# Phase-major x layout: ScalarE splits each input sample into phases before VectorE makes the hi/lo parts, with sample loads issued one slot earlier

A Trainium2 kernel in raw Bass, reviewed for correctness before it was run.

## The reference

~~~python
import numpy as np
import jax
import jax.numpy as jnp
def _softmax(x, axis=-1):
    return jax.nn.softmax(x, axis=axis)
def _gelu(x):
    return jax.nn.gelu(x, approximate=True)
def _silu(x):
    return jax.nn.silu(x)
def _sigmoid(x):
    return jax.nn.sigmoid(x)
def _layernorm(x, axis=-1, eps=1e-05):
    m = jnp.mean(x, axis=axis, keepdims=True)
    v = jnp.var(x, axis=axis, keepdims=True)
    return (x - m) / jnp.sqrt(v + eps)
def _scatter_add(tgt, idx, src, axis=0):
    return tgt.at[idx].add(src)
def _segment_sum(src, seg, n):
    return jax.ops.segment_sum(src, seg, n)
kernel_name = 'mk_cond_resid_d2_seqx_r2_8d22db'
def setup_inputs(seed: int=0):
    np.random.seed(seed)
    _w = jnp.asarray
    def _rec_inputs():
        import jax
        import jax.numpy as jnp
        _rk = jax.random.key(seed)
        x = -0.000125 + 0.9999 * jax.random.normal(jax.random.fold_in(_rk, 1), (64, 128, 2048), jnp.float32)
        _lenS = 128 - jax.random.randint(jax.random.fold_in(_rk, 7), (64,), 0, max(1, 128 // 4) + 1, jnp.int32)
        _lenS2 = 128 - jax.random.randint(jax.random.fold_in(_rk, 8), (64,), 0, max(1, 128 // 4) + 1, jnp.int32)
        cond_128 = 0.0061147 + 1.02565 * jax.random.normal(jax.random.fold_in(_rk, 11), (64, 128), jnp.float32)
        fside_S_0 = -0.022604 + 0.987366 * jax.random.normal(jax.random.fold_in(_rk, 12), (128,), jnp.float32)
        return (x, cond_128, fside_S_0)
    x, cond_128, fside_S_0 = _rec_inputs()
    def _L0_cond_setup():
        import jax, jax.numpy as jnp
        import numpy as np
        from jax import lax
        N, C_IN, L = (32, 128, 2048)
        C_OUT, K, GROUPS = (128, 9, 4)
        C_DIM, PAD, STRIDE = (128, 4, 1)
        key = jax.random.key(seed)
        k1, k2, k3, k4, k5 = jax.random.split(key, 5)
        x = jax.random.normal(k1, (N, C_IN, L), dtype=jnp.float32)
        c = jax.random.normal(k2, (N, C_DIM), dtype=jnp.float32)
        weight = jax.random.normal(k3, (C_OUT, C_IN // GROUPS, K), dtype=jnp.float32)
        c_weight = jax.random.normal(k4, (C_OUT, C_DIM), dtype=jnp.float32)
        bias = jax.random.normal(k5, (C_OUT,), dtype=jnp.float32)
        return {'x': x, 'c': c, 'weight': weight, 'c_weight': c_weight, 'bias': bias}
    _L0_cond_all = _L0_cond_setup()
    _L0_cond_in = {k: v for k, v in _L0_cond_all.items() if k in ('weight', 'c_weight')}
    del _L0_cond_all
    def _L1_cond_setup():
        import jax, jax.numpy as jnp
        import numpy as np
        K = 8
        T = 1.0
        D_EMBD = 128
        IN_C = 128
        OUT_C = 128
        BS = 32
        H = 2048
        HID = 128
        key = jax.random.key(seed)
        ks = jax.random.split(key, 10)
        s = lambda fan_in: 1.0 / np.sqrt(fan_in)
        return {'x': jax.random.normal(ks[0], (BS, IN_C, H), dtype=jnp.float32), 'embedding': jax.random.normal(ks[1], (BS, D_EMBD), dtype=jnp.float32), 'W0': jax.random.normal(ks[2], (D_EMBD, HID), dtype=jnp.float32) * s(D_EMBD), 'b0': jnp.zeros((HID,), dtype=jnp.float32), 'W1': jax.random.normal(ks[3], (HID, HID), dtype=jnp.float32) * s(HID), 'b1': jnp.zeros((HID,), dtype=jnp.float32), 'W2': jax.random.normal(ks[4], (HID, K), dtype=jnp.float32) * s(HID), 'b2': jnp.zeros((K,), dtype=jnp.float32), 'weight': jax.random.normal(ks[5], (K, OUT_C, IN_C, 1), dtype=jnp.float32) * s(IN_C), 'bias_k': jax.random.normal(ks[6], (K, OUT_C), dtype=jnp.float32) * 0.1}
    _L1_cond_all = _L1_cond_setup()
    _L1_cond_in = {k: v for k, v in _L1_cond_all.items() if k in ('W0', 'b0', 'W1', 'b1', 'W2', 'b2', 'weight', 'bias_k')}
    del _L1_cond_all
    return {'x': x, 'cond_128': cond_128, 'fside_S_0': fside_S_0, 'L0_cond_weight': _L0_cond_in['weight'], 'L0_cond_c_weight': _L0_cond_in['c_weight'], 'L1_cond_W0': _L1_cond_in['W0'], 'L1_cond_b0': _L1_cond_in['b0'], 'L1_cond_W1': _L1_cond_in['W1'], 'L1_cond_b1': _L1_cond_in['b1'], 'L1_cond_W2': _L1_cond_in['W2'], 'L1_cond_b2': _L1_cond_in['b2'], 'L1_cond_weight': _L1_cond_in['weight'], 'L1_cond_bias_k': _L1_cond_in['bias_k']}
def reference(x, cond_128, fside_S_0, L0_cond_weight, L0_cond_c_weight, L1_cond_W0, L1_cond_b0, L1_cond_W1, L1_cond_b1, L1_cond_W2, L1_cond_b2, L1_cond_weight, L1_cond_bias_k):
    import jax
    import jax.numpy as jnp
    def _L0_cond_ref(x, c, weight, c_weight, bias):
        import jax, jax.numpy as jnp
        import numpy as np
        from jax import lax
        N, C_IN, L = (32, 128, 2048)
        C_OUT, K, GROUPS = (128, 9, 4)
        C_DIM, PAD, STRIDE = (128, 4, 1)
        out = lax.conv_general_dilated(x, weight, window_strides=(STRIDE,), padding=[(PAD, PAD)], dimension_numbers=('NCH', 'OIH', 'NCH'), feature_group_count=GROUPS)
        ctx = jnp.einsum('nd,od->no', c, c_weight)
        out = out + ctx[:, :, None] + bias[None, :, None]
        return out
    def _L1_cond_ref(x, embedding, W0, b0, W1, b1, W2, b2, weight, bias_k):
        import jax, jax.numpy as jnp
        import numpy as np
        K = 8
        T = 1.0
        D_EMBD = 128
        IN_C = 128
        OUT_C = 128
        BS = 32
        H = 2048
        HID = 128
        h = jax.nn.gelu(embedding @ W0 + b0, approximate=False)
        h = jax.nn.gelu(h @ W1 + b1, approximate=False)
        att = jax.nn.softmax((h @ W2 + b2) / T, axis=-1)
        agg_w = jnp.einsum('bk,koi->boi', att, weight[..., 0])
        agg_b = att @ bias_k
        out = jnp.einsum('boi,bih->boh', agg_w, x) + agg_b[:, :, None]
        return out
    x = x + _L0_cond_ref(x, cond_128, L0_cond_weight, L0_cond_c_weight, fside_S_0)
    x = x + _L1_cond_ref(x, cond_128, L1_cond_W0, L1_cond_b0, L1_cond_W1, L1_cond_b1, L1_cond_W2, L1_cond_b2, L1_cond_weight, L1_cond_bias_k)
    return x
_drawn_inputs = setup_inputs
def setup_inputs(seed=0):
    import zlib
    import numpy as np
    out = dict(_drawn_inputs(seed))
    spreads = {'L1_cond_b0': (0.0, 0.627), 'L1_cond_b1': (0.0, 0.436), 'L1_cond_b2': (0.0, 0.348)}
    factors = {'L1_cond_bias_k': 33.446}
    for name, (base, spread) in spreads.items():
        noise = np.random.default_rng([zlib.crc32(name.encode()), seed]).standard_normal(out[name].shape)
        drawn = base * np.exp(spread * noise) if base else spread * noise
        out[name] = jnp.asarray(drawn.astype(out[name].dtype))
    for name, factor in factors.items():
        out[name] = (out[name] * factor).astype(out[name].dtype)
    return out
~~~

## The kernel before

This version passed the check below.

~~~python
from contextlib import ExitStack
import concourse.bass as bass
from concourse import mybir
F32 = mybir.dt.float32
F32R = mybir.dt.float32r
ALU = mybir.AluOpType
ACT = mybir.ActivationFunctionType
AX = mybir.AxisListType
P = 128
PH = 4
U = 4
Q = 32
DMA = 16
AHEAD = 3
LAG = 4
def after(sample, lag):
    n, k = sample
    return n + (k + lag) // U, (k + lag) % U
def number(sample):
    n, k = sample
    return n * U + k
def done(sample, each=1, lag=0):
    n, k = sample
    return n * (U * each) + (k + 1 + lag) * each
def buf(sample):
    return sample[1] % 2
def uses(sample):
    n, k = sample
    return n * (U // 2) + k // 2
def at_least(eng, sem, value):
    if isinstance(value, int) and value <= 0:
        return
    eng.wait_ge(sem, value)
def cond_resid_kernel(nc, x, cond, bias, conv_w, ctx_w, w0, b0, w1, b1, w2, b2, mix_w, mix_b, out):
    NS, C, T = x.shape
    CG, K = conv_w.shape[1:]
    G = C // CG
    NK = mix_b.shape[0]
    N = T // PH
    M = K + PH - 1
    ROUNDS = NS // U
    PC = NK + 1
    CONV, MIX = 3 * M, 3 * G
    STEPS = CONV + MIX
    assert C == P and CG == Q and G == PH and N == 512 and K == 2 * PH + 1 and NS % U == 0
    assert NK * NS == 512 and LAG * (G - 1) < MIX + 1
    with ExitStack() as stack:
        def sb(name, shape, dt=F32):
            return stack.enter_context(nc.sbuf_tensor(name, shape, dt))
        def sem(name):
            return stack.enter_context(nc.semaphore(name))
        def two(make, name, *args):
            return [make(f"{name}{k}", *args) for k in range(2)]
        x_in = two(sb, "x_in", [P, T])
        x_hi = two(sb, "x_hi", [P, 2, N + 2, 2], F32R)
        x_lo = two(sb, "x_lo", [P, 2, N + 2, 2], F32R)
        def x_inner(tile):
            return tile[:, :, 1:N + 1, :]
        def x_halo(tile):
            return tile[:, :, 0:N + 2:N + 1, :]
        def x_at(tile, rows, m):
            return tile[rows, m % PH // 2, m // PH:m // PH + N, m % 2]
        y_hi = two(sb, "y_hi", [P, G, N], F32R)
        y_lo = two(sb, "y_lo", [P, G, N], F32R)
        z_out = two(sb, "z_out", [P, T])
        par = [sb(f"par{k}", [P, PC]) for k in range(U)]
        mix_prod = sb("mix_prod", [P, NK, P])
        mix_sum_f = sb("mix_sum_f", [P, P])
        mix_f = sb("mix_f", [P, P])
        mix_parts = two(sb, "mix_parts", [P, 2, P], F32R)
        mix_rep = two(sb, "mix_rep", [P, G, 2, P], F32R)
        mix_dram = [nc.dram_tensor(f"mix_dram{k}", [P, 2, P], F32, kind="Internal").ap() for k in range(2)]
        cw_hi = sb("cw_hi", [P, M, P], F32R)
        cw_lo = sb("cw_lo", [P, M, P], F32R)
        cw_nat = sb("cw_nat", [P, CG, K])
        cw_rep = sb("cw_rep", [P, K, G, CG])
        wt_f = sb("wt_f", [P, K, Q])
        wt_hi = sb("wt_hi", [P, K, Q], F32R)
        wt_lo = sb("wt_lo", [P, K, Q], F32R)
        ctxw_nat = sb("ctxw_nat", [P, P])
        cond_nat = sb("cond_nat", [NS, P])
        cond_t = sb("cond_t", [P, NS])
        ctxw_t = sb("ctxw_t", [P, P])
        w0_sb = sb("w0_sb", [P, P])
        w1_sb = sb("w1_sb", [P, P])
        w2_sb = sb("w2_sb", [P, NK])
        b2_sb = sb("b2_sb", [1, NK])
        cols = sb("cols", [P, 3])
        mixb_sb = sb("mixb_sb", [NK, P])
        mixw_nat = sb("mixw_nat", [P, NK, P])
        mixw_t = sb("mixw_t", [P, NK, P])
        h1 = sb("h1", [P, NS])
        h2 = sb("h2", [P, NS])
        ident = sb("ident", [P, P])
        ones = sb("ones", [NS, P])
        logit = sb("logit", [NS, NK])
        top = sb("top", [NS, 1])
        ntop = sb("ntop", [NS, 1])
        expd = sb("expd", [NS, NK])
        total = sb("total", [NS, 1])
        inv = sb("inv", [NS, 1])
        att = sb("att", [NS, NK])
        mixb_t = sb("mixb_t", [P, NK])
        aggb_prod = sb("aggb_prod", [P, NS, NK])
        att_diag = sb("att_diag", [NS, NS, NK])
        ctx_c = sb("ctx_c", [P, NS])
        agg_b = sb("agg_b", [P, NS])
        table = sb("table", [P, NS, PC])
        ps = stack.enter_context(nc.psum_tensor("ps", [P, 8, 512], F32))
        y_ps = ps[:, 0:G, :]
        z_ps = ps[:, G:G + PH, :]
        wt_ps = ps[:, 0:3, :].rearrange("p b (k o) -> p (b k) o", k=4)
        weights_loaded = sem("weights_loaded")
        conv_w_loaded = sem("conv_w_loaded")
        ident_made = sem("ident_made")
        consts_made = sem("consts_made")
        cw_cleared = sem("cw_cleared")
        halos_cleared = sem("halos_cleared")
        taps_spread = sem("taps_spread")
        taps_turned = sem("taps_turned")
        wt_copied = sem("wt_copied")
        wt_split = sem("wt_split")
        cw_hi_placed = sem("cw_hi_placed")
        cw_lo_placed = sem("cw_lo_placed")
        cond_turned = sem("cond_turned")
        cond_copied = sem("cond_copied")
        mixw_turned = sem("mixw_turned")
        mixw_copied = sem("mixw_copied")
        mlp_mm = sem("mlp_mm")
        mlp_act = sem("mlp_act")
        soft = sem("soft")
        ctx_mm = sem("ctx_mm")
        ctx_made = sem("ctx_made")
        ctx_mix_mm = sem("ctx_mix_mm")
        att_mm = sem("att_mm")
        table_made = sem("table_made")
        x_loaded = two(sem, "x_loaded")
        x_hi_made = sem("x_hi_made")
        x_lo_made = sem("x_lo_made")
        y_ready = sem("y_ready")
        y_hi_made = sem("y_hi_made")
        y_lo_made = sem("y_lo_made")
        par_made = sem("par_made")
        prod_made = sem("prod_made")
        mix_sum = sem("mix_sum")
        mix_hi_made = sem("mix_hi_made")
        mix_made = sem("mix_made")
        mix_stored = two(sem, "mix_stored")
        mix_loaded = two(sem, "mix_loaded")
        z_ready = sem("z_ready")
        z_read = sem("z_read")
        z_stored = two(sem, "z_stored")
        def exists(sample):
            n, _ = sample
            return not isinstance(n, int) or 0 <= n < ROUNDS
        def is_sample(s, b):
            return isinstance(s[0], int) and number(s) == b
        def pipeline(eng, slot):
            last = ROUNDS - 1
            for k in range(U):
                slot((0, k))
            with eng.Fori(1, last) as n:
                for k in range(U):
                    slot((n, k))
            for s in range(U * last, NS + 2):
                slot((s // U, s % U))
        block = stack.enter_context(nc.Block())
        @block.sync
        def _(sp):
            def ahead(*values):
                for v in values:
                    if not isinstance(v, int):
                        sp.compute_val(v)
                return values
            def load(s):
                if not exists(s):
                    return
                b, taken = ahead(number(s), done(s, lag=-2))
                at_least(sp, x_lo_made, taken)
                sp.dma_start(x_in[buf(s)][:, :], x[b, :, :]).then_inc(x_loaded[buf(s)], DMA)
            def store_mix(s):
                if not exists(s):
                    return
                b = buf(s)
                made, taken = ahead(done(s), DMA * G * uses(s))
                sp.wait_ge(mix_made, made)
                at_least(sp, mix_loaded[b], taken)
                sp.dma_start(mix_dram[b][:, :, :], mix_parts[b][:, :, :].bitcast(F32)).then_inc(mix_stored[b], DMA)
            def load_mix(s):
                if not exists(s):
                    return
                b = buf(s)
                stored, mixed = ahead(DMA * (uses(s) + 1), done(s, PH, lag=-2))
                sp.wait_ge(mix_stored[b], stored)
                at_least(sp, z_ready, mixed)
                for r in range(PH):
                    sp.dma_start(mix_rep[b][Q * r:Q * r + Q, :, :, :].bitcast(F32).rearrange("c g h o -> c g (h o)"),
                                 mix_dram[b].rearrange("(g c) h o -> c g (h o)", g=G)).then_inc(mix_loaded[b], DMA)
            def store(s):
                if not exists(s):
                    return
                b, read = ahead(number(s), done(s, 2))
                sp.wait_ge(z_read, read)
                sp.dma_start(out[b, :, :], z_out[buf(s)][:, :]).then_inc(z_stored[buf(s)], DMA)
            sp.dma_start(cw_nat[:, :, :], conv_w[:, :, :]).then_inc(conv_w_loaded, DMA)
            load((0, 0))
            for to, of in (
                (cond_nat[:, :], cond[:, :]),
                (ctxw_nat[:, :], ctx_w[:, :]),
                (w0_sb[:, :], w0[:, :]),
                (cols[:, 0:1], bias.rearrange("(c a) -> c a", a=1)),
                (cols[:, 1:2], b0.rearrange("(c a) -> c a", a=1)),
                (cols[:, 2:3], b1.rearrange("(c a) -> c a", a=1)),
                (mixb_sb[:, :], mix_b[:, :]),
                (w1_sb[:, :], w1[:, :]),
                (w2_sb[:, :], w2[:, :]),
                (b2_sb[:, :], b2.rearrange("(a k) -> a k", a=1)),
                (mixw_nat[:, :, :], mix_w.rearrange("k o i a -> o k (i a)")),
            ):
                sp.dma_start(to, of).then_inc(weights_loaded, DMA)
            load((0, 1))
            load((0, 2))
            def slot(s):
                load(after(s, AHEAD))
                store_mix(s)
                store(after(s, -2))
                load_mix(s)
            pipeline(sp, slot)
            sp.wait_ge(z_stored[0], DMA * (NS // 2))
            sp.wait_ge(z_stored[1], DMA * (NS // 2))
        @block.tensor
        def _(pe):
            pe.wait_ge(ident_made, 2)
            pe.wait_ge(taps_spread, 1)
            for k in range(K):
                mm = pe.matmul(ps[:, k // 4, k % 4 * P:k % 4 * P + P],
                               cw_rep[:, k, :, :].rearrange("o q c -> o (q c)"), ident[:, :],
                               start=True, stop=k != K // 2)
                if k == K // 2:
                    mm = pe.matmul(ps[:, k // 4, k % 4 * P:k % 4 * P + P], ident[:, :], ident[:, :],
                                   start=False, stop=True)
            mm.then_inc(taps_turned, 1)
            def turn_cond():
                pe.wait_ge(weights_loaded, DMA * 11)
                pe.transpose(ps[:, 4, 0:NS], cond_nat[:, :], ident[0:NS, 0:NS])
                pe.transpose(ps[:, 4, 3 * P:3 * P + NK], mixb_sb[:, :], ident[0:NK, 0:NK])
                pe.transpose(ps[:, 4, P:2 * P], ctxw_nat[:, :], ident[:, :]).then_inc(cond_turned, 1)
            def first_layer():
                pe.wait_ge(cond_copied, 3)
                pe.matmul(ps[:, 5, 0:NS], w0_sb[:, :], cond_t[:, :], start=True, stop=True).then_inc(mlp_mm, 1)
                pe.matmul(ps[:, 4, 0:NS], ctxw_t[:, :], cond_t[:, :], start=True, stop=True).then_inc(ctx_mm, 1)
            def turn_mixw():
                for k in range(NK):
                    mm = pe.transpose(ps[:, 6 + k // 4, k % 4 * P:k % 4 * P + P], mixw_nat[:, k, :], ident[:, :])
                mm.then_inc(mixw_turned, 1)
            def second_layer():
                pe.wait_ge(mlp_act, 1)
                pe.matmul(ps[:, 5, 0:NS], w1_sb[:, :], h1[:, :], start=True, stop=True).then_inc(mlp_mm, 1)
            def third_layer():
                pe.wait_ge(mlp_act, 2)
                pe.wait_ge(consts_made, 1)
                pe.matmul(ps[0:NS, 5, 0:NK], h2[:, :], w2_sb[:, :], start=True, stop=False)
                pe.matmul(ps[0:NS, 5, 0:NK], ones[0:1, 0:NS], b2_sb[:, :], start=False, stop=True).then_inc(mlp_mm, 1)
            def context_mixed():
                pe.wait_ge(mixw_copied, 1)
                pe.wait_ge(ctx_made, 1)
                for k in range(NK):
                    mm = pe.matmul(ps[:, 6, k * NS:(k + 1) * NS], mixw_t[:, k, :], ctx_c[:, :], start=True, stop=True)
                mm.then_inc(ctx_mix_mm, 1)
            def attention():
                pe.wait_ge(soft, 7)
                pe.matmul(ps[:, 7, :], ones[:, :], att_diag[:, :, :].rearrange("p s k -> p (s k)"),
                          start=True, stop=True).then_inc(att_mm, 1)
            between = {4: (turn_cond,), 10: (first_layer, turn_mixw), 20: (second_layer,), 28: (third_layer,),
                       32: (context_mixed,), 44: (attention,)}
            def conv_step(s, g, i):
                if not exists(s):
                    return
                rows = slice(Q * g, Q * g + Q)
                if i == 0:
                    if g == 0:
                        pe.wait_ge(x_lo_made, done(s))
                    at_least(pe, y_lo_made, done(s, G, lag=-2) + g + 1)
                m, term = i // 3, i % 3
                w, xx = ((cw_hi, x_hi), (cw_lo, x_hi), (cw_hi, x_lo))[term]
                mm = pe.matmul(y_ps[:, g, :], w[rows, m, :], x_at(xx[buf(s)], rows, m),
                               start=i == 0, stop=i == CONV - 1)
                if i == CONV - 1:
                    mm.then_inc(y_ready, 1)
            def mix_step(s, r, i):
                if not exists(s):
                    return
                rows = slice(Q * r, Q * r + Q)
                if i == 0:
                    if r == 0:
                        pe.wait_ge(y_lo_made, done(s, G))
                        pe.wait_ge(mix_loaded[buf(s)], DMA * G * (uses(s) + 1))
                    at_least(pe, z_read, done(s, 2, lag=-2) + r // 2 + 1)
                g, term = i // 3, i % 3
                h, yy = ((0, y_hi), (1, y_hi), (0, y_lo))[term]
                mm = pe.matmul(z_ps[:, r, :], mix_rep[buf(s)][rows, g, h, :], yy[buf(s)][rows, g, :],
                               start=i == 0, stop=i == MIX - 1)
                if i == MIX - 1:
                    mm.then_inc(z_ready, 1)
            def step(s, t, i):
                if i < CONV:
                    conv_step(s, t, i)
                else:
                    mix_step(after(s, -1), t, i - CONV)
            def slot(s):
                for i in range(STEPS):
                    if is_sample(s, 0) and i in between:
                        for part in between[i]:
                            part()
                    for t in range(PH):
                        if i >= LAG * t:
                            step(s, t, i - LAG * t)
                        else:
                            step(after(s, -1), t, i - LAG * t + STEPS)
            pe.wait_ge(cw_hi_placed, PH)
            pe.wait_ge(cw_lo_placed, PH)
            pe.wait_ge(halos_cleared, 4)
            pipeline(pe, slot)
        def copy_taps(eng, groups, write):
            eng.wait_ge(taps_turned, 1)
            for g in groups:
                rows = slice(Q * g, Q * g + Q)
                write(wt_f[rows, :, :], wt_ps[rows, 0:K, Q * g:Q * g + Q]).then_inc(wt_copied, 1)
        @block.scalar
        def _(act):
            def round_y(s, g):
                if not exists(s):
                    return
                act.wait_ge(y_ready, done(s, G, lag=-1) + g + 1)
                if g == 0:
                    at_least(act, z_ready, done(s, PH, lag=-2))
                nc.scalar.activation(y_hi[buf(s)][:, g, :], y_ps[:, g, :], ACT.Copy).then_inc(y_hi_made, 1)
            def take_z(s, h):
                if not exists(s):
                    return
                act.wait_ge(z_ready, done(s, PH, lag=-1) + 2 * h + 2)
                if h == 0:
                    act.wait_ge(par_made, done(s))
                    at_least(act, z_stored[buf(s)], DMA * uses(s))
                pair = slice(2 * h, 2 * h + 2)
                nc.scalar.activation(z_out[buf(s)][:, :].rearrange("c (n q) -> c q n", q=PH)[:, pair, :], z_ps[:, pair, :],
                                     ACT.Identity, bias=par[s[1]][:, NK:NK + 1]).then_inc(z_read, 1)
            def copy(o, i):
                return nc.scalar.activation(o, i, ACT.Copy)
            copy_taps(act, (2, 3), copy)
            act.wait_ge(wt_split, 1)
            act.wait_ge(cw_cleared, 1)
            for r in range(PH):
                copy(cw_hi[:, r:r + K, Q * r:Q * r + Q], wt_hi[:, :, :].bitcast(F32)).then_inc(cw_hi_placed, 1)
            act.wait_ge(weights_loaded, DMA * 11)
            act.wait_ge(mlp_mm, 1)
            nc.scalar.activation(h1[:, :], ps[:, 5, 0:NS], ACT.Gelu, bias=cols[:, 1:2]).then_inc(mlp_act, 1)
            act.wait_ge(mlp_mm, 2)
            nc.scalar.activation(h2[:, :], ps[:, 5, 0:NS], ACT.Gelu, bias=cols[:, 2:3]).then_inc(mlp_act, 1)
            act.wait_ge(soft, 3)
            nc.scalar.activation(expd[:, :], logit[:, :], ACT.Exp, bias=ntop[:, 0:1]).then_inc(mlp_act, 1)
            def slot(s):
                take_z(after(s, -2), 0)
                take_z(after(s, -2), 1)
                for g in range(G):
                    round_y(s, g)
            pipeline(act, slot)
        @block.vector
        def _(dve):
            def round_x(s):
                if not exists(s):
                    return
                dve.wait_ge(x_loaded[buf(s)], DMA * (uses(s) + 1))
                at_least(dve, y_ready, done(s, G, lag=-2))
                nc.vector.tensor_copy(x_inner(x_hi[buf(s)]), x_in[buf(s)][:, :].rearrange("p (n h e) -> p h n e", h=2, e=2)).then_inc(x_hi_made, 1)
            def rest_x(s):
                if not exists(s):
                    return
                dve.wait_ge(x_hi_made, done(s))
                nc.vector.tensor_tensor(x_inner(x_lo[buf(s)]), x_in[buf(s)][:, :].rearrange("p (n h e) -> p h n e", h=2, e=2),
                                        x_inner(x_hi[buf(s)]).bitcast(F32), ALU.subtract).then_inc(x_lo_made, 1)
            def rest_y(s, g):
                if not exists(s):
                    return
                dve.wait_ge(y_hi_made, done(s, G, lag=-1) + g + 1)
                if g == 0:
                    at_least(dve, z_ready, done(s, PH, lag=-2))
                nc.vector.tensor_tensor(y_lo[buf(s)][:, g, :], y_ps[:, g, :], y_hi[buf(s)][:, g, :].bitcast(F32),
                                        ALU.subtract).then_inc(y_lo_made, 1)
            dve.wait_ge(conv_w_loaded, DMA)
            nc.vector.tensor_copy(cw_rep[:, :, :, :],
                                  cw_nat[:, :, :].rearrange("o c k -> o k c").unsqueeze(2)
                                  .broadcast_to([P, K, G, CG])).then_inc(taps_spread, 1)
            copy_taps(dve, (0, 1), nc.vector.tensor_copy)
            dve.wait_ge(wt_copied, PH)
            nc.vector.tensor_copy(wt_hi[:, :, :], wt_f[:, :, :]).then_inc(wt_split, 1)
            dve.wait_ge(wt_split, 1)
            nc.vector.tensor_tensor(wt_lo[:, :, :], wt_f[:, :, :], wt_hi[:, :, :].bitcast(F32),
                                    ALU.subtract).then_inc(wt_split, 1)
            dve.wait_ge(wt_split, 2)
            dve.wait_ge(cw_cleared, 2)
            for r in range(PH):
                nc.vector.tensor_copy(cw_lo[:, r:r + K, Q * r:Q * r + Q], wt_lo[:, :, :].bitcast(F32)
                                      ).then_inc(cw_lo_placed, 1)
            round_x((0, 0))
            rest_x((0, 0))
            dve.wait_ge(cond_turned, 1)
            nc.vector.tensor_copy(cond_t[:, :], ps[:, 4, 0:NS]).then_inc(cond_copied, 1)
            nc.vector.tensor_copy(ctxw_t[:, :], ps[:, 4, P:2 * P]).then_inc(cond_copied, 1)
            nc.vector.tensor_copy(mixb_t[:, :], ps[:, 4, 3 * P:3 * P + NK]).then_inc(cond_copied, 1)
            round_x((0, 1))
            dve.wait_ge(ctx_mm, 1)
            nc.vector.tensor_scalar(ctx_c[:, :], ps[:, 4, 0:NS], cols[:, 0:1], None, ALU.add).then_inc(ctx_made, 1)
            dve.wait_ge(mixw_turned, 1)
            nc.vector.tensor_copy(mixw_t[:, :, :].rearrange("i k o -> i (k o)"),
                                  ps[:, 6:8, :].rearrange("i b n -> i (b n)")).then_inc(mixw_copied, 1)
            dve.wait_ge(mlp_mm, 3)
            nc.vector.tensor_copy(logit[:, :], ps[0:NS, 5, 0:NK]).then_inc(soft, 1)
            dve.wait_ge(soft, 1)
            nc.vector.tensor_reduce(top[:, :], logit[:, :], AX.X, ALU.max).then_inc(soft, 1)
            dve.wait_ge(soft, 2)
            nc.vector.tensor_scalar(ntop[:, :], top[:, :], -1.0, None, ALU.mult).then_inc(soft, 1)
            dve.wait_ge(mlp_act, 3)
            nc.vector.tensor_reduce(total[:, :], expd[:, :], AX.X, ALU.add).then_inc(soft, 1)
            dve.wait_ge(soft, 4)
            nc.vector.reciprocal(inv[:, :], total[:, :]).then_inc(soft, 1)
            dve.wait_ge(soft, 5)
            nc.vector.tensor_scalar(att[:, :], expd[:, :], inv[:, 0:1], None, ALU.mult).then_inc(soft, 1)
            dve.wait_ge(soft, 6)
            nc.vector.tensor_tensor(att_diag[:, :, :], ident[0:NS, 0:NS].unsqueeze(2).broadcast_to([NS, NS, NK]),
                                    att[:, :].unsqueeze(1).broadcast_to([NS, NS, NK]), ALU.mult).then_inc(soft, 1)
            rest_x((0, 1))
            dve.wait_ge(att_mm, 1)
            nc.vector.tensor_copy(table[:, :, 0:NK], ps[:, 7, :].rearrange("p (s k) -> p s k", k=NK)
                                  ).then_inc(table_made, 1)
            dve.wait_ge(ctx_mix_mm, 1)
            nc.vector.tensor_tensor(aggb_prod[:, :, :], ps[:, 6, :].rearrange("p (k s) -> p s k", k=NK),
                                    mixb_t[:, :].unsqueeze(1).broadcast_to([P, NS, NK]),
                                    ALU.add).then_inc(table_made, 1)
            dve.wait_ge(table_made, 2)
            nc.vector.tensor_tensor(aggb_prod[:, :, :], aggb_prod[:, :, :], table[:, :, 0:NK],
                                    ALU.mult).then_inc(table_made, 1)
            dve.wait_ge(table_made, 3)
            nc.vector.tensor_reduce(agg_b[:, :], aggb_prod[:, :, :], AX.X, ALU.add).then_inc(table_made, 1)
            dve.wait_ge(table_made, 4)
            nc.vector.tensor_tensor(table[:, :, NK:NK + 1].rearrange("p s a -> p (s a)"), agg_b[:, :],
                                    ctx_c[:, :], ALU.add).then_inc(table_made, 1)
            def slot(s):
                if not is_sample(s, 0):
                    round_x(after(s, 1))
                    rest_x(after(s, 1))
                for g in range(G):
                    rest_y(s, g)
            pipeline(dve, slot)
        @block.gpsimd
        def _(pool):
            nc.gpsimd.memset(ident[:, :], 0.0).then_inc(ident_made, 1)
            pool.wait_ge(ident_made, 1)
            nc.gpsimd.affine_select(out=ident[:, :], in_=ident[:, :], compare_op=ALU.not_equal, fill=1.0,
                                    base=0, pattern=[[-1, P]], channel_multiplier=1).then_inc(ident_made, 1)
            for part in (cw_hi, cw_lo):
                nc.gpsimd.memset(part[:, :, :].bitcast(F32), 0.0).then_inc(cw_cleared, 1)
            for part in (x_hi, x_lo):
                for k in range(2):
                    nc.gpsimd.memset(x_halo(part[k]).bitcast(F32), 0.0).then_inc(halos_cleared, 1)
            nc.gpsimd.memset(ones[:, :], 1.0).then_inc(consts_made, 1)
            def mix_matrix(s):
                if not exists(s):
                    return
                at_least(pool, z_read, done(s, 2, lag=-U))
                nc.gpsimd.tensor_copy(par[s[1]][:, :], table[:, number(s), :]).then_inc(par_made, 1)
                pool.wait_ge(par_made, done(s))
                for k in range(0, NK, NK // 2):
                    ks = slice(k, k + NK // 2)
                    nc.gpsimd.tensor_tensor(mix_prod[:, ks, :], mixw_t[:, ks, :],
                                            par[s[1]][:, ks].unsqueeze(2).broadcast_to([P, NK // 2, P]),
                                            ALU.mult).then_inc(prod_made, 1)
                pool.wait_ge(prod_made, done(s, 2))
                for n, half in enumerate((4, 2)):
                    nc.gpsimd.tensor_tensor(mix_prod[:, 0:half, :], mix_prod[:, 0:half, :],
                                            mix_prod[:, half:2 * half, :], ALU.add).then_inc(mix_sum, 1)
                    pool.wait_ge(mix_sum, done(s, 3, lag=-1) + n + 1)
                nc.gpsimd.tensor_tensor(mix_sum_f[:, :], mix_prod[:, 0, :], mix_prod[:, 1, :],
                                        ALU.add).then_inc(mix_sum, 1)
                pool.wait_ge(mix_sum, done(s, 3))
                nc.gpsimd.tensor_tensor(mix_f[:, :], mix_sum_f[:, :], ident[:, :], ALU.add)
                at_least(pool, mix_stored[buf(s)], DMA * uses(s))
                nc.gpsimd.tensor_tensor(mix_parts[buf(s)][:, 0, :], mix_sum_f[:, :], ident[:, :],
                                        ALU.add).then_inc(mix_hi_made, 1)
                pool.wait_ge(mix_hi_made, done(s))
                nc.gpsimd.tensor_tensor(mix_parts[buf(s)][:, 1, :], mix_f[:, :],
                                        mix_parts[buf(s)][:, 0, :].bitcast(F32),
                                        ALU.subtract).then_inc(mix_made, 1)
                pool.wait_ge(mix_made, done(s))
            pool.wait_ge(table_made, 5)
            pool.wait_ge(mixw_copied, 1)
            pipeline(pool, mix_matrix)
_INS = ["x", "cond_128", "fside_S_0", "L0_cond_weight", "L0_cond_c_weight", "L1_cond_W0", "L1_cond_b0",
        "L1_cond_W1", "L1_cond_b1", "L1_cond_W2", "L1_cond_b2", "L1_cond_weight", "L1_cond_bias_k"]
def kernel(**inputs):
    import numpy as np
    import concourse.bacc as bacc
    from concourse.bass_utils import run_bass_kernel_spmd
    nc = bacc.Bacc("TRN2", target_bir_lowering=False, num_devices=1)
    arrays, args = {}, []
    for name in _INS:
        a = np.ascontiguousarray(inputs[name])
        arrays[f"in_{name}_dram"] = a
        args.append(nc.dram_tensor(f"in_{name}_dram", a.shape, mybir.dt.from_np(a.dtype), kind="ExternalInput").ap())
    shape = inputs["x"].shape
    args.append(nc.dram_tensor("out_dram", shape, F32, kind="ExternalOutput").ap())
    cond_resid_kernel(nc, *args)
    r = run_bass_kernel_spmd(nc, [arrays], core_ids=[0])
    return r.results[0]["out_dram"]
~~~

## The change

The input sample is stored phase-major, so every moving operand that the convolution reads from `x_hi` and `x_lo` is a contiguous run of 512 elements. A new ScalarE step, `split_phases`, copies `x_in` into a double-buffered `x_ph` with the phases separated, and VectorE makes the rounded part and the remainder from dense rows. `x_in` is now free as soon as the split is done, so its reload is gated on `x_split_ph` and runs four samples ahead.

~~~diff
--- before.py
+++ after.py
@@ -10,9 +10,9 @@
 PH = 4
 U = 4
 Q = 32
 DMA = 16
-AHEAD = 3
+AHEAD = 4
 LAG = 4
 def after(sample, lag):
     n, k = sample
     return n + (k + lag) // U, (k + lag) % U
@@ -51,16 +51,17 @@
             return stack.enter_context(nc.semaphore(name))
         def two(make, name, *args):
             return [make(f"{name}{k}", *args) for k in range(2)]
         x_in = two(sb, "x_in", [P, T])
-        x_hi = two(sb, "x_hi", [P, 2, N + 2, 2], F32R)
-        x_lo = two(sb, "x_lo", [P, 2, N + 2, 2], F32R)
+        x_ph = two(sb, "x_ph", [P, PH, N])
+        x_hi = two(sb, "x_hi", [P, PH, N + 2], F32R)
+        x_lo = two(sb, "x_lo", [P, PH, N + 2], F32R)
         def x_inner(tile):
-            return tile[:, :, 1:N + 1, :]
+            return tile[:, :, 1:N + 1]
         def x_halo(tile):
-            return tile[:, :, 0:N + 2:N + 1, :]
+            return tile[:, :, 0:N + 2:N + 1]
         def x_at(tile, rows, m):
-            return tile[rows, m % PH // 2, m // PH:m // PH + N, m % 2]
+            return tile[rows, m % PH, m // PH:m // PH + N]
         y_hi = two(sb, "y_hi", [P, G, N], F32R)
         y_lo = two(sb, "y_lo", [P, G, N], F32R)
         z_out = two(sb, "z_out", [P, T])
         par = [sb(f"par{k}", [P, PC]) for k in range(U)]
@@ -134,8 +135,9 @@
         ctx_mix_mm = sem("ctx_mix_mm")
         att_mm = sem("att_mm")
         table_made = sem("table_made")
         x_loaded = two(sem, "x_loaded")
+        x_split_ph = sem("x_split_ph")
         x_hi_made = sem("x_hi_made")
         x_lo_made = sem("x_lo_made")
         y_ready = sem("y_ready")
         y_hi_made = sem("y_hi_made")
@@ -175,9 +177,9 @@
             def load(s):
                 if not exists(s):
                     return
                 b, taken = ahead(number(s), done(s, lag=-2))
-                at_least(sp, x_lo_made, taken)
+                at_least(sp, x_split_ph, taken)
                 sp.dma_start(x_in[buf(s)][:, :], x[b, :, :]).then_inc(x_loaded[buf(s)], DMA)
             def store_mix(s):
                 if not exists(s):
                     return
@@ -219,8 +221,9 @@
             ):
                 sp.dma_start(to, of).then_inc(weights_loaded, DMA)
             load((0, 1))
             load((0, 2))
+            load((0, 3))
             def slot(s):
                 load(after(s, AHEAD))
                 store_mix(s)
                 store(after(s, -2))
@@ -327,8 +330,15 @@
                 rows = slice(Q * g, Q * g + Q)
                 write(wt_f[rows, :, :], wt_ps[rows, 0:K, Q * g:Q * g + Q]).then_inc(wt_copied, 1)
         @block.scalar
         def _(act):
+            def split_phases(s):
+                if not exists(s):
+                    return
+                act.wait_ge(x_loaded[buf(s)], DMA * (uses(s) + 1))
+                at_least(act, x_lo_made, done(s, lag=-2))
+                nc.scalar.activation(x_ph[buf(s)][:, :, :], x_in[buf(s)][:, :].rearrange("c (n q) -> c q n", q=PH),
+                                     ACT.Copy).then_inc(x_split_ph, 1)
             def round_y(s, g):
                 if not exists(s):
                     return
                 act.wait_ge(y_ready, done(s, G, lag=-1) + g + 1)
@@ -346,13 +356,15 @@
                 nc.scalar.activation(z_out[buf(s)][:, :].rearrange("c (n q) -> c q n", q=PH)[:, pair, :], z_ps[:, pair, :],
                                      ACT.Identity, bias=par[s[1]][:, NK:NK + 1]).then_inc(z_read, 1)
             def copy(o, i):
                 return nc.scalar.activation(o, i, ACT.Copy)
+            split_phases((0, 0))
             copy_taps(act, (2, 3), copy)
             act.wait_ge(wt_split, 1)
             act.wait_ge(cw_cleared, 1)
             for r in range(PH):
                 copy(cw_hi[:, r:r + K, Q * r:Q * r + Q], wt_hi[:, :, :].bitcast(F32)).then_inc(cw_hi_placed, 1)
+            split_phases((0, 1))
             act.wait_ge(weights_loaded, DMA * 11)
             act.wait_ge(mlp_mm, 1)
             nc.scalar.activation(h1[:, :], ps[:, 5, 0:NS], ACT.Gelu, bias=cols[:, 1:2]).then_inc(mlp_act, 1)
             act.wait_ge(mlp_mm, 2)
@@ -361,24 +373,25 @@
             nc.scalar.activation(expd[:, :], logit[:, :], ACT.Exp, bias=ntop[:, 0:1]).then_inc(mlp_act, 1)
             def slot(s):
                 take_z(after(s, -2), 0)
                 take_z(after(s, -2), 1)
+                split_phases(after(s, 2))
                 for g in range(G):
                     round_y(s, g)
             pipeline(act, slot)
         @block.vector
         def _(dve):
             def round_x(s):
                 if not exists(s):
                     return
-                dve.wait_ge(x_loaded[buf(s)], DMA * (uses(s) + 1))
+                dve.wait_ge(x_split_ph, done(s))
                 at_least(dve, y_ready, done(s, G, lag=-2))
-                nc.vector.tensor_copy(x_inner(x_hi[buf(s)]), x_in[buf(s)][:, :].rearrange("p (n h e) -> p h n e", h=2, e=2)).then_inc(x_hi_made, 1)
+                nc.vector.tensor_copy(x_inner(x_hi[buf(s)]), x_ph[buf(s)][:, :, :]).then_inc(x_hi_made, 1)
             def rest_x(s):
                 if not exists(s):
                     return
                 dve.wait_ge(x_hi_made, done(s))
-                nc.vector.tensor_tensor(x_inner(x_lo[buf(s)]), x_in[buf(s)][:, :].rearrange("p (n h e) -> p h n e", h=2, e=2),
+                nc.vector.tensor_tensor(x_inner(x_lo[buf(s)]), x_ph[buf(s)][:, :, :],
                                         x_inner(x_hi[buf(s)]).bitcast(F32), ALU.subtract).then_inc(x_lo_made, 1)
             def rest_y(s, g):
                 if not exists(s):
                     return
~~~

## The check

The check is the build for the chip, then a run in the instruction-level simulator with its race detector on. The run must end, and the outputs must be finite and agree with the reference within bounds. The ways it can end:

A. it passes
B. a data race: two accesses to the same memory (SBUF, PSUM or DRAM) that nothing orders, a PSUM bank conflict among them
C. a semaphore race: a wait that different increments can meet, or an increment or clear that is not ordered with a wait and can change what the wait sees
D. deadlock or hang: instructions wait on each other for ever, whether the build finds the cycle, the simulator stops, or the run times out
E. NaN or inf turns up in an output or on the way
F. wrong values: finite, but they differ from the reference by more than the check allows
G. a read of memory that was never written or still holds another tile's data, or an access out of bounds
H. the build refuses the kernel: no space, an operand or instruction that the hardware rules do not allow, or a check of the builder such as low-precision accumulation
I. the chip stops the program with an error

## The review, before the run

**Layout.** The old view put t = 4n + 2h + e at `[h, n, e]`. The new view `"c (n q) -> c q n"` puts t = 4n + q at `[q, n]`, so q = 2h + e.
- `x_at` now takes `tile[rows, m % PH, m // PH:m // PH + N]`, the same phase and shift as before.
- The largest m is 11, so the slice ends at 2 + 512 = 514, the row width.
- The halo slice `0:N + 2:N + 1` gives columns 0 and 513. Inner columns 1..512 complete the row, so nothing is read unwritten.
- The GpSimd halo clears and the VectorE writes of `x_inner` share no element. PE waits for `halos_cleared` 4.

**x_in.** The writer is `load(s)` and the only reader is now `split_phases(s)`.
- RAW is `act.wait_ge(x_loaded[buf(s)], DMA * (uses(s) + 1))`.
- WAR is `at_least(sp, x_split_ph, taken)` with taken = number − 1, which means splits 0..s−2 are done. Sample s−2 was the last user of that buffer.
- Two loads never share one `x_loaded` semaphore in flight, because the second is issued only after the split that waited for the first.

**x_ph.** Act writes it; `round_x` and `rest_x` read it.
- RAW is `dve.wait_ge(x_split_ph, done(s))`.
- WAR is `at_least(act, x_lo_made, done(s, lag=-2))`, so `rest_x(s-2)` is finished. That instruction waited on `x_hi_made`, so `round_x(s-2)` is finished too.

**x_hi, x_lo.** `round_x(s)` still waits for `y_ready` at 4(s−1), which means all four groups of conv s−2 are done. Its overwrite of what `rest_x(s-2)` read is ordered through conv s−2, and again through the split's `x_lo_made` wait.

**Counts.** Loads 0..3 come from the prologue. Slots 0..59 load 4..63, and `exists` stops the rest. Inside `Fori(1, 15)` the largest load is sample (15, 3) = 63. Splits 0 and 1 are in Act's prologue and slots 0..61 split 2..63. `x_split_ph` ends at 64, the largest value waited for. Act alone raises it, in order.

**Deadlock, the place that deserves the least trust.** The split sits in Act's in-order stream between `take_z(s-2)` and `round_y(s)`, and SP's load of s+4 waits for split s+2.
- In the prologue, load 2 needs split 0, which waits only for load 0. Load 3 needs split 1, which follows the tap copies and needs nothing later on SP.
- All eleven weight DMAs are issued before SP's first blocking load. VectorE's `round_x((0, 1))` needs split 1, which Act reaches before it waits for `mlp_mm`.
- Act slot s first needs `take_z(s-2)`. Its last z group ends in PE slot s at step 11, and PE there needs `rest_x(s)` and `rest_y(s-1, 0..2)`. Both are in VectorE slot s−1, fed by Act slots s−2 and s−1.
- Split s+2 then needs load s+2, issued in SP slot s−2, and `rest_x(s)`, already done.
- SP slot s waits on Act slot s before `store_mix(s)` and `load_mix(s)`. Mix s starts only in PE slot s+1 at step 36. Up to its split, Act slot s needs `mix_loaded` only for s−2 and the store of s−4, both from SP slot s−2.
- Every edge points to an earlier slot or earlier in the same slot, so there is no cycle.

**PSUM.** The split touches only SBUF. The existing `y_ready`, `y_hi_made`, `y_lo_made`, `z_ready` and `z_read` waits still order each bank, whatever delay the split adds to `round_y`.

**Build.** Operand shapes agree at [128, 4, 512] and the patterns have fewer dimensions than before. fp32 starts are 4-byte aligned. SBUF comes to about 168 KiB per partition with the extra 16 KiB, below the roughly 208 KiB usable that the Trainium skill's SBUF page gives. The inner columns of the fp32r operands `x_hi` and `x_lo` are still written as F32R by VectorE.

**Numerics.** `ACT.Copy` from fp32 to fp32, with no scale or bias, carries the value unchanged. The hi and lo parts and the matmul order are as before.

Chances: A 0.92, B 0.02, C 0.01, D 0.02, E 0.003, F 0.01, G 0.005, H 0.01, I 0.002.

Forecast: A

## The result

The version passed the check. It also gave the right result on a Trainium2 chip.

## An earlier try

An earlier version of this change deadlocked:

~~~text
DeadlockException: Deadlock detected!
simulate(): machine quiescent with 19 timeline(s) still parked — deadlock:
  core 0 I-2907: parked on SemWait { wait: SyncWait { sync_type: semaphore, id: 118, ant_name: Some("soft"), wait_mode: sem_ge_imm, wait_value: Some(3), wait_reg: None }, receive_overhead_ns: 8 }
  core 0 I-2909: parked on DeviceAcquire { device: Engine { engine: Activation, component: WAIT_STAGE }, role: OTHER, parts: DeviceParts { mask: 65535, mode: 0 } }
  core 0 I-2911: parked on DeviceAcquire { device: Engine { engine: Activation, component: WAIT_STAGE }, role: OTHER, parts: DeviceParts { mask: 65535, mode: 0 } }
  core 0 I-3235: parked on SemWait { wait: SyncWait { sync_type: semaphore, id: 126, ant_name: Some("x_split_ph"), wait_mode: sem_ge_imm, wait_value: Some(2), wait_reg: None }, receive_overhead_ns: 7 }
  core 0 I-3237: parked on DeviceAcquire { device: Engine { engine: DVE, component: WAIT_STAGE }, role: OTHER, parts: DeviceParts { mask: 65535, mode: 0 } }
  core 0 I-3239: parked on DeviceAcquire { device: Engine { engine: DVE, component: WAIT_STAGE }, role: OTHER, parts: DeviceParts { mask: 65535, mode: 0 } }
[cut]
~~~

From that version to this one:

~~~diff
--- before.py
+++ after.py
@@ -363,6 +363,7 @@
             act.wait_ge(cw_cleared, 1)
             for r in range(PH):
                 copy(cw_hi[:, r:r + K, Q * r:Q * r + Q], wt_hi[:, :, :].bitcast(F32)).then_inc(cw_hi_placed, 1)
+            split_phases((0, 1))
             act.wait_ge(weights_loaded, DMA * 11)
             act.wait_ge(mlp_mm, 1)
             nc.scalar.activation(h1[:, :], ps[:, 5, 0:NS], ACT.Gelu, bias=cols[:, 1:2]).then_inc(mlp_act, 1)
@@ -370,7 +371,6 @@
             nc.scalar.activation(h2[:, :], ps[:, 5, 0:NS], ACT.Gelu, bias=cols[:, 2:3]).then_inc(mlp_act, 1)
             act.wait_ge(soft, 3)
             nc.scalar.activation(expd[:, :], logit[:, :], ACT.Exp, bias=ntop[:, 0:1]).then_inc(mlp_act, 1)
-            split_phases((0, 1))
             def slot(s):
                 take_z(after(s, -2), 0)
                 take_z(after(s, -2), 1)
~~~

## Which parts matter

Each of these was run through the same check:

- the change without its part at lines 373 to 380 (from `dve.wait_ge(x_loaded[buf(s)], DMA * (uses(s) + 1))`) of the kernel before: failed with a data race ("RaceCondition: Single-core race (core 0) / READ(x_in0) without proper synchronization with prior op WRITE(x_in0) that updates x_loaded0 to 32, but this READ only waited on x_loaded0 >= 16. The prior op is SDMA packets on HWDGE queue of SP (qSPDynamicHW) engines 0,1,2,3,4,5,6,7,8,9,10,11,12,13,14,15 (#14 on engine 0). / Prior Instruction I-67 :  SP DMACopy wait:S[x_split_ph]>=1 out=[dt.float32@x_in0_set:[[2048, 128], [1, 2048]]] in=[dt.float32@in_x_dram_set+524288:[[2048, 128], [1, 2048]]] queue=qSPDynamicHW mode=Copy oob_is_err=True cce_op=AluOpType.bypa")

## Why

**The ScalarE and VectorE prologues are the riskiest place, and a run decides it.**

In the earlier try, ScalarE's code order was `act.wait_ge(soft, 3)`, then the `expd` activation, then `split_phases((0, 1))`. VectorE's code order is `round_x((0, 1))`, then `ctx_c`, `mixw_t`, `logit` and `top`, then `ntop`, whose increment makes `soft` 3.

- `round_x((0, 1))` waits for `x_split_ph` 2, and the second split stood behind ScalarE's wait for `soft` 3.
- The third `soft` increment stands behind VectorE's wait in `round_x((0, 1))`.
- So each engine waited for an instruction behind the other's wait. The deadlock report names both: `soft` at 3 and `x_split_ph` at 2.

The final version puts `split_phases((0, 1))` before ScalarE's waits for `mlp_mm` and `soft`. Of VectorE, what stands before it needs only work that comes before `round_x((0, 1))`; its other needs are the tap matmuls on PE, GpSimd's `ident_made` and `cw_cleared`, and loads that wait for nothing.
- `copy_taps` needs `taps_spread` by way of `taps_turned`, and the `cw_hi` copies need `wt_split` 1. Both come before any `round_x` on VectorE.
- The split's own load is unconditional: for `load((0, 1))`, `taken` is 0 and `at_least` emits no wait.
- Moving that one call turned the deadlock into a pass.

**Reload of `x_in`.** `load(s)` now waits for `x_split_ph` at s − 1, which means the split of sample s−2 is done. That is enough because `split_phases` is the sole reader of `x_in`.

The run without the VectorE part shows the other case. There `round_x` and `rest_x` still read `x_in`, and the detector reported a read that had waited for `x_loaded0` at 16 against a write that raises it to 32. The writing DMA had waited only for `x_split_ph` at 1. Its source offset, 524288, is 2 × 128 × 2048, so it is the load of sample 2. The new gate and the move of both VectorE reads to `x_ph` belong together.

**Reuse of `x_ph`.** The write of sample s waits on `at_least(act, x_lo_made, done(s, lag=-2))`. `rest_x` is the last reader and itself waits for `x_hi_made`, so one wait covers both readers. VectorE's reads are ordered by `dve.wait_ge(x_split_ph, done(s))`. Leaving out the `x_lo_made` wait would leave nothing that orders split 3 after `rest_x((0, 1))`, which reads the same rows; from split 4 on, the `z_ready` wait of the `take_z` before the split already implies that order, since PE waits for the same `x_lo_made` count earlier in that slot; not run.

**Counts with `AHEAD` at 4.** Samples 0 to 3 come from the prologue and 4 to 63 from slots 0 to 59. Had `load((0, 3))` been forgotten, split 3 would wait for `x_loaded1` at 32 with only 16 given. The next load into that buffer, sample 5, waits for split 3, so the pair would hang; not run.

**Values.** The old index `[h, n, e]` is t = 4n + 2h + e and the new `[q, n]` is t = 4n + q. `x_at` therefore picks the same elements, and the largest slice end, 514, is the row width. Mixing the two layouts between writer and `x_at` would feed PE the wrong phases; no run shown got as far as comparing such values.

The runs do not show which of the remaining waits are strictly needed, nor whether the change is faster.

## On a chip

The simulator pass alone would leave open how the ScalarE copy, the F32R rounding and the real engine timing behave on silicon. The reported Trainium2 run gave the right result, which settles the values for that run. Speed rests on nothing shown.

## The review in hindsight

The review forecast A and was right. The step that decided it was in the deadlock part: "VectorE's `round_x((0, 1))` needs split 1, which Act reaches before it waits for `mlp_mm`." That position is exactly what separates the passing version from the earlier try. It placed the least trust in the deadlock area, which is where the earlier try failed.

Its `x_in` part, "the only reader is now `split_phases(s)`", is the fact on which the new reload gate stands, and the run without the VectorE part confirms it by racing.

One weakness is of detail. It did not follow that sentence to the counterpart of the wait: VectorE's `soft` increments come after `round_x((0, 1))`, so the split must also precede `act.wait_ge(soft, 3)`. The order it quoted implies this, but naming `soft` would have shown how narrow the margin is.

## What to carry to other kernels

When a step moves to another engine, its prologue calls enter a second in-order stream: write out both streams and check that no call stands behind a wait whose signal stands behind that call's own consumer. When a buffer's reuse gate moves to a new semaphore, list every reader of the buffer and confirm that the new semaphore counts after the last of them. In the runs shown, the first mistake gave a deadlock and the second a data race.
